# A change to a kernel

A Trainium2 kernel in raw Bass. Each change is traced through the code before it is run; then its result is given, and at the end why.

## The inputs

From the reference program:

~~~python
kernel_name = 'mk_xattn_ffn_d2_seqx_r8_19fb0f'
~~~

The reference program's inputs, by name, type and shape:

~~~text
x: float32 [16, 128, 256]
ctx_2048: float32 [16, 128, 256]
L0_ffn_base_w: float32 [256, 256]
L0_ffn_base_b: float32 [256]
L0_ffn_router_w: float32 [8, 256]
L0_ffn_router_b: float32 [8]
L0_ffn_lora_A: float32 [8, 256, 16]
L0_ffn_lora_B: float32 [8, 16, 256]
L1_xattn_gamma: float32 []
L1_ffn_w1: float32 [1024, 256]
L1_ffn_w2: float32 [256, 1024]
L1_ffn_gamma: float32 [256]
~~~

## The kernel

This version passes the check below. Parts that the changes do not touch are left out, as marked.

~~~python
from contextlib import ExitStack
import concourse.bass as bass
from concourse import mybir
F32 = mybir.dt.float32
BF16 = mybir.dt.bfloat16
U32 = mybir.dt.uint32
I32 = mybir.dt.int32
ALU = mybir.AluOpType
ACT = mybir.ActivationFunctionType
AX = mybir.AxisListType
NB = 16
P = 128
D = 256
DH = 16
H0 = D // DH
H1 = P // DH
FT = D // P
NE = 8
ER = 128
NFF = D + ER + NE
HID = 1024
HT = HID // P
PARTS = 3
RUN = PARTS * DH
STK = 6 * DH
STM = STK + 2
G = 4
LN_EPS = 1e-5
RMS_EPS = 1e-6
QEPS = 1e-5
SCALE = DH ** -0.5
MASKED = -1e30
ROUND = 12582912.0
LORA_SCALE = 2.0
Q_SINGLE = (0, 0, 1)
K_SINGLE = (0, 1, 0)
LOAD, PREP, SCORE0, MID, SCORE1, LATE = 3, 2, 1, 0, -1, -2
FIRST, LAST = -PREP, NB - 1 - LATE
W_ITERATIONS = (0, 1)
LOOP = (1 - LATE, NB - LOAD)
X_GROUPS = ((0, 1), (1, 2), (2, 4), (4, NB))
S_ORDER = [SCORE0] * (H0 // G) + [SCORE1] * H1
ST_ORDER = [MID] * (H0 // G) + [LATE] * H1
T_MAX1, T_MAX0, T_XH1, T_Q0, T_GATED, T_BACK = range(6)
T_ORDER = [LATE, SCORE0, MID, PREP, MID, LATE]
UT_ORDER = [MID, LATE]
def active(t, offset):
    return not isinstance(t, int) or 0 <= t + offset < NB
def ordinal(order, n, t):
    start = t if isinstance(t, int) else LOOP[0]
    before = sum(active(u, o) for u in range(FIRST, start) for o in order)
    here = sum(active(t, o) for o in order[:n])
    return before + here if isinstance(t, int) else (t - LOOP[0]) * len(order) + before + here
class Steps:
    def __init__(self, engine, sem, b, per):
        self.engine, self.sem, self.at = engine, sem, b * per
    def done(self, instruction):
        instruction.then_inc(self.sem, 1)
        self.at = self.at + 1
        return self
    def wait(self):
        self.engine.wait_ge(self.sem, self.at)
def head_column(h):
    return (h % H1) * FT + h // H1
def column_head(c):
    return (c % FT) * H1 + c // FT
def program(nc, x, kv, w_ff, base_b, router_b, lora_b, attn_gamma, w1, w2, mlp_gamma, out):
    with ExitStack() as ctx:
        def sb(name, shape, dt=F32):
            return ctx.enter_context(nc.sbuf_tensor(name, shape, dt))
        def bank(name, shape, dt=F32):
            return ctx.enter_context(nc.psum_tensor(name, shape, dt))
        def sem(name):
            return ctx.enter_context(nc.semaphore(name))
        k_parts = nc.dram_tensor("k_parts", [NB, 2, P, PARTS * D], BF16, kind="Internal").ap()
        q0_parts = nc.dram_tensor("q0_parts", [NB, P, PARTS * D], BF16, kind="Internal").ap()
        q1_parts = nc.dram_tensor("q1_parts", [NB, P, PARTS * D], BF16, kind="Internal").ap()
# ... lines 78 to 96 left out
        w_mean = sb("w_mean", [P, 2])
# ... lines 98 to 147 left out
        xh1_t = sb("xh1_t", [P, FT, P])
# ... lines 149 to 152 left out
        gap = sb("gap", [P, 1])
        e2 = sb("e2", [P, 1])
# ... lines 155 to 163 left out
        stats3 = sb("stats3", [P, 6])
        mv3 = sb("mv3", [P, 2])
        rms_in = sb("rms_in", [P, 1])
        rms = sb("rms", [P, 1])
        xn = sb("xn", [P, D])
        amax = sb("amax", [P, 2])
        amax_c = sb("amax_c", [P, 2])
        arec = sb("arec", [P, 2])
        qscale = sb("qscale", [P, 2])
        dequant = sb("dequant", [P, 2])
# ... lines 174 to 176 left out
        hid = sb("hid", [P, HID])
        hr = sb("hr", [P, HID])
        hq = sb("hq", [P, HID], BF16)
# ... lines 180 to 184 left out
        ps_t = bank("ps_t", [P, 512])
# ... lines 186 to 226 left out
        t_read = sem("t_read")
# ... lines 228 to 234 left out
        xh1_turned = sem("xh1_turned")
        ff_ready = sem("ff_ready")
        router_step = sem("router_step")
        e2_ready = sem("e2_ready")
# ... lines 239 to 245 left out
        rms_step = sem("rms_step")
# ... lines 247 to 249 left out
        gelu_done = sem("gelu_done")
        hr_ready = sem("hr_ready")
        hq_turned = sem("hq_turned")
        y_ready = sem("y_ready")
        stored = sem("stored")
        in_step = sem("in_step")
        out_step = sem("out_step")
        w_step = sem("w_step")
        STREAM_DONE = sum(active(u, o) for u in range(FIRST, LAST + 1) for o in T_ORDER)
        block = ctx.enter_context(nc.Block())
        def stream(b):
            return xs[:, b * D:(b + 1) * D] if isinstance(b, int) else xs[:, bass.ts(b, D)]
        def iterations(engine, body):
            for t in range(FIRST, LOOP[0]):
                body(t, t % 2)
            with engine.Fori(0, (LOOP[1] - LOOP[0]) // 2) as turn:
                body(turn * 2 + LOOP[0], LOOP[0] % 2)
                body(turn * 2 + (LOOP[0] + 1), (LOOP[0] + 1) % 2)
            for t in range(LOOP[1], LAST + 1):
                body(t, t % 2)
        def plain(engine):
            engine.sem_inc(waited, 1)
        def run_rows(parts):
            return bass.AP(parts.tensor, parts.offset, [[D, RUN], [DH * PARTS * D, H1], [1, D]])
        def single_rows(parts, part):
            return bass.AP(parts.tensor, parts.offset + part * D,
                           [[PARTS * D, DH], [DH * PARTS * D, H1], [1, D]])
# ... lines 277 to 283 left out
        def _(sp):
            def load_kv(b):
                sp.wait_ge(k_split_step, b * 4)
                sp.wait_ge(v0_placed, b)
                sp.dma_start(kv_in[:, :, :], kv[b]).then_inc(kv_landed, 16)
            def load_v1(b):
                sp.wait_ge(v1_placed, b)
                sp.dma_start(v1_in[:, :], kv[b, :, 0, :]).then_inc(v1_landed, 16)
            def store_k(b):
                sp.wait_ge(k_split_step, b * 4 + 4)
                sp.dma_start(k_parts[b].rearrange("l p c -> p l c"),
                             k_split[:, :, :, :].rearrange("p l t c -> p l (t c)")).then_inc(k_parts_out, 16)
            def store_q0(t):
                b = t + PREP
                sp.wait_ge(t_read, ordinal(T_ORDER, T_Q0, t) + 1)
                sp.dma_start(q0_parts[b], q0_t[:, :, :].rearrange("p t c -> p (t c)")).then_inc(q0_parts_out, 16)
            def store_q1(b):
                sp.wait_ge(ln2_step, b * 8 + 8)
                sp.dma_start(q1_parts[b], q1_split[:, :, :].rearrange("p t c -> p (t c)")).then_inc(q1_parts_out, 16)
            def load_stacks0(b, odd):
                if not (isinstance(b, int) and b < 2):
                    sp.wait_ge(pv0_done, b - 1)
                sp.wait_ge(k_parts_out, b * 16 + 16)
                load_stack(sp, k0, odd, k_parts[b, 0], [PARTS - 1 - n for n in K_SINGLE], k0_landed)
                sp.wait_ge(q0_parts_out, b * 16 + 16)
                load_stack(sp, q0, odd, q0_parts[b], Q_SINGLE, q0_landed)
            def load_k1(b, odd):
                if not (isinstance(b, int) and b < 2):
                    sp.wait_ge(pv1_done, b - 1)
                load_stack(sp, k1, odd, k_parts[b, 1], [PARTS - 1 - n for n in K_SINGLE], k1_landed)
            def load_q1(b, odd):
                sp.wait_ge(q1_parts_out, b * 16 + 16)
                load_stack(sp, q1, odd, q1_parts[b], Q_SINGLE, q1_landed)
            def max0_rows(t, odd):
                sp.wait_ge(t_read, ordinal(T_ORDER, T_MAX0, t) + 1)
                for n in range(2):
                    sp.dma_start(q0[STK + n:STK + n + 1, odd, :].rearrange("r (c q) -> r c q", c=H0),
                                 max0_t[n * H0:(n + 1) * H0, :]).then_inc(max0_landed, 16)
            def max1_rows(t, odd):
                sp.wait_ge(t_read, ordinal(T_ORDER, T_MAX1, t) + 1)
                for n in range(2):
                    sp.dma_start(q1[STK + n:STK + n + 1, odd, :].rearrange("r (h q) -> r h q", h=H1),
# ... lines 326 to 330 left out
            for dst, src in ((wff_sb[:, :, :], w_ff.rearrange("(k p) n -> p k n", p=P)),
# ... lines 332 to 335 left out
                             (mlp_gamma_all[:, :], mlp_gamma.partition_broadcast(P))):
                sp.dma_start(dst, src).then_inc(weights_in, 16)
            def body(t, odd):
                if active(t, LATE):
                    max1_rows(t, (odd + LATE) % 2)
                if active(t, SCORE1):
                    store_q1(t + SCORE1)
                    load_k1(t + SCORE1, (odd + SCORE1) % 2)
                    load_q1(t + SCORE1, (odd + SCORE1) % 2)
                if active(t, SCORE0):
                    max0_rows(t, (odd + SCORE0) % 2)
                if active(t, SCORE1):
                    load_v1(t + SCORE1)
                if active(t, PREP):
                    store_k(t + PREP)
                if active(t, LOAD):
                    load_kv(t + LOAD)
                if active(t, PREP):
                    store_q0(t)
                    load_stacks0(t + PREP, (odd + PREP) % 2)
                if isinstance(t, int) and t == FIRST:
                    sp.dma_start(w1_sb[:, :].rearrange("p (k n) -> p k n", k=FT),
                                 w1.rearrange("(k p) n -> p k n", p=P)).then_inc(mlp_weights_in, 16)
                    sp.dma_start(w2_sb[:, :].rearrange("p (k n) -> p k n", k=HT),
                                 w2.rearrange("(k p) n -> p k n", p=P)).then_inc(mlp_weights_in, 16)
            iterations(sp, body)
            with sp.Fori(0, NB) as b:
                sp.wait_ge(out_step, b * 8 + 8)
                sp.dma_start(out[b], y[:, :]).then_inc(stored, 16)
            sp.wait_ge(stored, NB * 16)
        @block.gpsimd
        def _(pool):
            for tile, value in ((ident, 0.0), (ident_bf, 0.0), (mask_q, 0.0), (mask_k, 0.0)):
                pool.memset(tile[:], value).then_inc(masks_zeroed, 1)
# ... lines 370 to 389 left out
            def split_k_high(b):
# ... lines 391 to 393 left out
                plain(pool)
                step.done(pool.tensor_scalar(k_split[:, :, 2, :], kv_in[:, :, :], 1.0, None, ALU.mult)).wait()
                step.done(pool.tensor_tensor(k_rest[:, :, :], kv_in[:, :, :], k_split[:, :, 2, :], ALU.subtract))
            def split_k_mid(b):
# ... lines 398 to 407 left out
            def place_v0(b, odd):
# ... lines 409 to 412 left out
                pool.tensor_scalar(v0[:, odd, :, 0:DH], kv_in[:, 1, :].rearrange("p (h d) -> p h d", d=DH), 1.0, None,
                                   ALU.mult).then_inc(v0_placed, 1)
            def place_v1(b):
                pool.wait_ge(v1_landed, b * 16 + 16)
                pool.wait_ge(pv1_done, b)
                plain(pool)
                pool.tensor_scalar(v1[:, :, 0:DH], v1_in[:, :].rearrange("p (h d) -> p h d", d=DH), 1.0, None,
                                   ALU.mult).then_inc(v1_placed, 1)
            def rstd(b, per, ln_step, after, mv, var, out_, sem_, steps):
                pool.wait_ge(ln_step, b * per + after)
                step = Steps(pool, sem_, b, steps)
                plain(pool)
                step.done(pool.tensor_scalar(var[:, :], mv[:, 1:2], LN_EPS, None, ALU.add)).wait()
                step.done(pool.tensor_tensor(out_[:, :], var[:, :], neg_half[:, :], ALU.pow))
                return step
            def mid(b):
# ... lines 429 to 432 left out
                step.done(pool.tensor_tensor(x1b[:, :], x1[:, :], base_b_all[:, :], ALU.add))
            def body(t, odd):
                if active(t, PREP):
                    split_k_high(t + PREP)
                    rstd(t + PREP, 7, ln0_step, 2, mv0, var0, rstd0, rstd0_step, 2)
                    split_k_mid(t + PREP)
                if active(t, MID):
                    mid(t + MID)
                if active(t, PREP):
                    split_k_low(t + PREP)
                    place_v0(t + PREP, (odd + PREP) % 2)
                if active(t, MID):
                    rstd(t + MID, 8, ln2_step, 3, mv2, var2, rstd2, rstd2_step, 2)
                if active(t, SCORE1):
                    place_v1(t + SCORE1)
            iterations(pool, body)
            with pool.Fori(0, NB) as b:
                pool.wait_ge(in_step, b * 10 + 2)
                step = Steps(pool, rms_step, b, 2)
                plain(pool)
                step.done(pool.tensor_scalar(rms_in[:, :], mv3[:, 1:2], 1.0 + RMS_EPS, LN_EPS * RMS_EPS, ALU.mult,
                                             ALU.add)).wait()
                step.done(pool.tensor_tensor(rms[:, :], rms_in[:, :], neg_half[:, :], ALU.pow))
        @block.tensor
        def _(pe):
            pe.wait_ge(consts_ready, 11)
            def take_t(use, t):
                n = ordinal(T_ORDER, use, t)
                if not (isinstance(n, int) and n == 0):
                    pe.wait_ge(t_read, n)
            def take_ut(use, t):
                n = ordinal(UT_ORDER, use, t)
                if not (isinstance(n, int) and n == 0):
                    pe.wait_ge(ut_read, n)
            def take_s(use, t, order, freed):
                n = ordinal(order, use, t)
                if not (isinstance(n, int) and n < 2):
                    pe.wait_ge(freed, n - 1)
# ... lines 471 to 481 left out
            def scores1_t(t, odd, h):
                b = t + LATE
                odd = (odd + LATE) % 2
                if h == 0:
                    pe.wait_ge(max1_landed, b * 32 + 32)
                take_s(H0 // G + h, t, ST_ORDER, st_exped)
                for f in range(FT):
                    last = pe.matmul(ps_st[h % 2][:, f * D:(f + 1) * D], k1[0:STM, odd, h * D + f * P:h * D + (f + 1) * P],
                                     q1[0:STM, odd, h * D:(h + 1) * D], start=(f == 0), stop=True, skip_group_check=True)
                last.then_inc(st_ready, 1)
# ... lines 492 to 519 left out
            def pv0(t, odd, g):
                b = t + MID
                if g == 0:
                    pe.wait_ge(v0_placed, b + 1)
                    pe.wait_ge(u0_copied, b)
                    if not (isinstance(t, int) and t + LATE - 1 < 0):
                        pe.wait_ge(u1_copied, t + LATE)
                pe.wait_ge(st_exped, ordinal(ST_ORDER, g, t) + 1)
                for j in range(G):
# ... lines 529 to 574 left out
            def turn_max0(t):
                b = t + SCORE0
                pe.wait_ge(max0_step, b * 2 + 2)
                take_t(T_MAX0, t)
                pe.transpose(ps_t_h[0:2 * H0, 0, :], max0_split[:, :, :].rearrange("p s h -> p (s h)"),
                             ident_bf[:, :]).then_inc(max0_turned, 1)
            def moe(t):
                b = t + MID
                pe.wait_ge(ln1_step, b * 5 + 5)
                take_t(T_XH1, t)
                for f in range(FT):
                    last = pe.transpose(ps_t[:, f * P:(f + 1) * P], xh1[:, f * P:(f + 1) * P], ident[:, :])
                last.then_inc(xh1_turned, 1)
                pe.wait_ge(t_read, ordinal(T_ORDER, T_XH1, t) + 1)
                pe.wait_ge(ut_read, ordinal(UT_ORDER, 0, t) + 1)
                pe.wait_ge(ln2_step, b * 8)
                if isinstance(b, int) and b == 0:
                    pe.wait_ge(weights_in, 6 * 16)
                    pe.wait_ge(w_step, 3)
                for f in range(FT):
                    last = pe.matmul(ps_ut[:, 0:NFF - D], xh1_t[:, f, :], wff_sb[:, f, D:NFF], start=(f == 0),
                                     stop=(f == FT - 1), skip_group_check=True)
                last.then_inc(ff_ready, 1)
                for f in range(FT):
                    pe.matmul(ps_ff[:, 0:D], xh1_t[:, f, :], wff_sb[:, f, 0:D], start=(f == 0), stop=False,
                              skip_group_check=True)
            def turn_gated(t):
                b = t + MID
                pe.wait_ge(router_step, b * 12 + 12)
                take_t(T_GATED, t)
                pe.transpose(ps_t[:, 0:P], gated[:, :], ident[:, :]).then_inc(gated_turned, 1)
            def lora(t):
                pe.wait_ge(t_read, ordinal(T_ORDER, T_GATED, t) + 1)
                pe.matmul(ps_ff[:, 0:D], gated_t[:, :], lora_b_sb[:, :], start=False, stop=True,
                          skip_group_check=True).then_inc(lora_done, 1)
            def turn_q0(t):
                b = t + PREP
# ... lines 612 to 625 left out
            def body(t, odd):
# ... lines 627 to 645 left out
                    turn_u0(t)
                if first:
                    scores0(t, odd, 3)
                for h in range(G):
                    if late:
                        scores1_t(t, odd, h)
                if first:
                    turn_max0(t)
                if mid_:
                    moe(t)
                if late:
                    scores1_t(t, odd, G)
                if active(t, PREP):
                    turn_q0(t)
                for h in range(2):
                    if second:
# ... lines 662 to 687 left out
                    scores1(t, odd, 7)
                if isinstance(t, int) and t == FIRST + 1:
                    pe.wait_ge(w_step, 2)
                    pe.matmul(ps_ff[:, 0:2], ones[:, :], w_sum[:, :], start=True, stop=True).then_inc(w_total, 1)
            iterations(pe, body)
            def turn_input(b):
                pe.wait_ge(in_step, b * 10 + 9)
                for f in range(FT):
                    last = pe.transpose(ps_t_h[:, f, :], xq[:, f * P:(f + 1) * P], ident_bf[:, :])
                last.then_inc(xq_turned, 1)
            def up(b):
                pe.wait_ge(in_step, b * 10 + 10)
                pe.wait_ge(gelu_done, b * 2)
                for n in range(2):
                    for f in range(FT):
                        last = pe.matmul(ps_st[n][:, :], xq_t[:, f, :], w1_q[:, f, n * 512:(n + 1) * 512],
                                         start=(f == 0), stop=(f == FT - 1))
                    last.then_inc(hid_ready, 1)
            def turn_hidden(b):
                pe.wait_ge(out_step, b * 8 + 6)
                for k in range(HT):
                    last = pe.transpose(ps_ut_bf[:, k, :], hq[:, k * P:(k + 1) * P], ident_bf[:, :])
                last.then_inc(hq_turned, 1)
            def down(b):
                pe.wait_ge(out_step, b * 8 + 7)
                for k in range(HT):
                    last = pe.matmul(ps_ff[:, 0:D], hq_t[:, k, :], w2_q[:, k, :], start=(k == 0), stop=(k == HT - 1))
                last.then_inc(y_ready, 1)
            def mlp(b):
                turn_hidden(b)
                turn_input(b + 1)
                down(b)
                up(b + 1)
            pe.wait_ge(t_read, STREAM_DONE)
            pe.wait_ge(wq_step, 4)
            turn_input(0)
            up(0)
            with pe.Fori(0, NB - 1) as b:
                mlp(b)
            turn_hidden(NB - 1)
            down(NB - 1)
        @block.scalar
        def _(act):
            def exp0(t, g):
                b = t + MID
                if g == 0:
                    act.wait_ge(pv0_done, b)
                act.wait_ge(st_ready, ordinal(ST_ORDER, g, t) + 1)
                act.activation(p0[:, g, :], ps_st[g % 2][:, :], ACT.Exp, scale=SCALE).then_inc(st_exped, 1)
            def exp1(t, h):
                b = t + LATE
                if h == 0:
                    act.wait_ge(pv1_done, b)
                act.wait_ge(st_ready, ordinal(ST_ORDER, H0 // G + h, t) + 1)
                act.activation(p1[:, h, :], ps_st[h % 2][:, :], ACT.Exp, scale=SCALE).then_inc(st_exped, 1)
            def round_weight(n, w):
                act.wait_ge(w_step, 5)
                act.activation(w[:, :], w[:, :], ACT.Identity, scale=w_scale[:, n:n + 1],
                               bias=round_all[:, :]).then_inc(w_rounded, 1)
            def body(t, odd):
                late, mid_ = active(t, LATE), active(t, MID)
                b, bl = t + MID, t + LATE
                if mid_:
                    exp0(t, 0)
                    exp0(t, 1)
                    exp0(t, 2)
                if late:
                    act.wait_ge(max1_turned, bl + 1)
                    act.wait_ge(max1_landed, bl * 32)
                    act.copy(max1_t[:, :, :], ps_t_h[0:2 * H1, 0:FT, :]).then_inc(t_read, 1)
                if mid_:
                    exp0(t, 3)
                    act.wait_ge(pv0_done, b + 1)
                    act.wait_ge(ut0_turned, b)
                    act.copy(u0[:, :, :].rearrange("p g q -> p (g q)"), ps_u[:, :]).then_inc(u0_copied, 1)
                if late:
                    for h in range(G):
                        exp1(t, h)
                if active(t, SCORE0):
                    act.wait_ge(max0_turned, t + SCORE0 + 1)
                    act.wait_ge(max0_landed, (t + SCORE0) * 32)
                    act.copy(max0_t[:, :], ps_t_h[0:2 * H0, 0, :]).then_inc(t_read, 1)
                if mid_:
                    act.wait_ge(xh1_turned, b + 1)
                    act.copy(xh1_t[:, :, :].rearrange("p f q -> p (f q)"), ps_t[:, 0:D]).then_inc(t_read, 1)
                if late:
                    exp1(t, G)
                if mid_:
                    act.wait_ge(router_step, b * 12 + 3)
                    act.activation(e2[:, :], gap[:, :], ACT.Exp).then_inc(e2_ready, 1)
                if active(t, PREP):
                    act.wait_ge(q0_turned, t + PREP + 1)
                    act.wait_ge(q0_parts_out, (t + PREP) * 16)
                    act.copy(q0_t[:, :, :].rearrange("p t c -> p (t c)"), ps_t_bf[:, 0:PARTS * D]).then_inc(t_read, 1)
                if late:
                    exp1(t, G + 1)
                    exp1(t, G + 2)
                if mid_:
                    act.wait_ge(gated_turned, b + 1)
                    act.copy(gated_t[:, :], ps_t[:, 0:P]).then_inc(t_read, 1)
                if late:
                    exp1(t, G + 3)
                    act.wait_ge(pv1_done, bl + 1)
                    act.wait_ge(ut1_turned, bl)
                    act.copy(u1[:, :, :].rearrange("p g q -> p (g q)"), ps_u[:, :]).then_inc(u1_copied, 1)
                if isinstance(t, int) and t in W_ITERATIONS:
                    n = W_ITERATIONS.index(t)
                    round_weight(n, (w1_sb, w2_sb)[n])
            iterations(act, body)
            def round_input(b):
                act.wait_ge(in_step, b * 10 + 8)
                act.activation(xr[:, :], xn[:, :], ACT.Identity, scale=qscale[:, 0:1], bias=round_all[:, :]).then_inc(xr_ready, 1)
            def gelu(b):
                for n in range(2):
                    act.wait_ge(hid_ready, b * 2 + n + 1)
                    act.activation(hid[:, n * 512:(n + 1) * 512], ps_st[n][:, :], ACT.Gelu,
                                   scale=dequant[:, 0:1]).then_inc(gelu_done, 1)
            def round_hidden(b):
                act.wait_ge(out_step, b * 8 + 4)
                act.activation(hr[:, :], hid[:, :], ACT.Identity, scale=qscale[:, 1:2], bias=round_all[:, :]).then_inc(hr_ready, 1)
            def mlp(b):
                round_hidden(b)
                round_input(b + 1)
                gelu(b + 1)
            act.wait_ge(t_read, STREAM_DONE)
            round_input(0)
            gelu(0)
            with act.Fori(0, NB - 1) as b:
                mlp(b)
            round_hidden(NB - 1)
        @block.vector
        def _(dve):
            def row_stats(step, src, stats, mv):
                plain(dve)
                step.done(dve.bn_stats(stats[:, :], src)).wait()
                plain(dve)
                step.done(dve.bn_aggr(mv[:, :], stats[:, :]))
            def split_q(step, xh, rest, split):
                step.done(dve.tensor_copy(split[:, 0, :], xh[:, :])).wait()
                step.done(dve.tensor_tensor(rest[:, :], xh[:, :], split[:, 0, :], ALU.subtract)).wait()
                step.done(dve.tensor_copy(split[:, 1, :], rest[:, :])).wait()
                step.done(dve.tensor_tensor(split[:, 2, :], rest[:, :], split[:, 1, :], ALU.subtract))
            def normalise(out_, src, mv, rstd):
                return dve.tensor_scalar(out_[:, :], src, mv[:, 0:1], rstd[:, :], ALU.subtract, ALU.mult)
            def prep0_stats(b):
                group = next(i for i, (_, end) in enumerate(X_GROUPS) if b < end) if isinstance(b, int) else -1
                dve.wait_ge(x_landed[group], 16)
                row_stats(Steps(dve, ln0_step, b, 7), stream(b), stats0, mv0)
            def prep0(b):
# ... lines 837 to 839 left out
                dve.wait_ge(q0_turned, b)
                step.done(normalise(xh0, stream(b), mv0, rstd0)).wait()
                split_q(step, xh0, rest0, q0_split)
            def maxima(t, order, use, out_, src):
                dve.wait_ge(s_ready, ordinal(order, use, t) + 1)
                dve.tensor_reduce(out_, src, AX.X, ALU.max, negate=True).then_inc(s_reduced, 1)
            def split_max(step, top_, high, low):
                step.done(dve.tensor_copy(high, top_)).wait()
                step.done(dve.tensor_tensor(low, top_, high, ALU.subtract))
            def maxima0(t, g):
                maxima(t, S_ORDER, g, max0[:, g * G:(g + 1) * G], ps_s[g % 2][:, :].rearrange("p (j k) -> p j k", j=G))
            def maxima1(t, h):
                maxima(t, S_ORDER, H0 // G + h, max1[:, :, h], ps_s[h % 2][:, :].rearrange("p (f k) -> p f k", f=FT))
# ... lines 853 to 862 left out
            def attention0_out(t):
# ... lines 864 to 866 left out
                ut = ps_ut[:, :].rearrange("p (c w) -> p c w", c=H0)
                step.done(dve.reciprocal(rz0[:, :], ut[:, :, DH])).wait()
                dve.tensor_tensor(a0[:, :].rearrange("p (f h d) -> p h f d", f=FT, d=DH),
                                  ps_ut[:, :].rearrange("p (h f w) -> p h f w", h=H1, f=FT)[:, :, :, 0:DH],
                                  rz0[:, :].rearrange("p (h f) -> p h f", f=FT).unsqueeze(3).broadcast_to([P, H1, FT, DH]),
                                  ALU.mult).then_inc(ut_read, 1)
                dve.wait_ge(ut_read, ordinal(UT_ORDER, 0, t) + 1)
                dve.wait_ge(rstd1_step, b * 3)
                step.done(dve.tensor_tensor(x1[:, :], a0[:, :], stream(b), ALU.add)).wait()
                row_stats(step, x1[:, :], stats1, mv1)
            def ln1(b):
                step = Steps(dve, ln1_step, b, 5)
                step.at = step.at + 4
                dve.wait_ge(rstd1_step, b * 3 + 2)
                dve.wait_ge(xh1_turned, b)
                step.done(normalise(xh1, x1[:, :], mv1, rstd1))
            def router(b):
# ... lines 884 to 889 left out
                plain(dve)
                step.done(dve.max(top[:, :], logits[:, :])).wait()
                step.done(dve.tensor_tensor(gap[:, :], top[:, 1:2], top[:, 0:1], ALU.subtract))
                plain(dve)
# ... lines 894 to 925 left out
            def attention1_out(t):
# ... lines 927 to 929 left out
                ut = ps_ut[:, :].rearrange("p (c w) -> p c w", c=FT * H1)
                step.done(dve.reciprocal(rz1[:, :], ut[:, :, DH])).wait()
                step.done(dve.tensor_scalar(rzg1[:, :], rz1[:, :], attn_gamma_all[:, 0:1], None, ALU.mult)).wait()
                dve.tensor_tensor(a1[:, :, :].rearrange("p f (h d) -> p (f h) d", d=DH), ut[:, :, 0:DH],
                                  rzg1[:, :].unsqueeze(2).broadcast_to([P, FT * H1, DH]), ALU.mult).then_inc(ut_read, 1)
            def stream_out(t):
                b = t + LATE
                dve.wait_ge(back_turned, b + 1)
                here = stream(b)
                dve.tensor_tensor(here, ps_t[:, 0:D], here, ALU.add).then_inc(t_read, 1)
            def weight_scales():
                step = Steps(dve, w_step, 0, 5)
# ... lines 942 to 944 left out
                dve.wait_ge(w_total, 1)
                step.done(dve.tensor_scalar(w_mean[:, :], ps_ff[:, 0:2], 1.0 / (D * HID), QEPS, ALU.mult, ALU.max)).wait()
                step.done(dve.reciprocal(w_scale[:, :], w_mean[:, :]))
                step.done(dve.memset(round_all[:, :], ROUND))
            def clip_weight(n, w_q, w):
                step = Steps(dve, wq_step, n, 2)
                flat = w_q[:, :, :].rearrange("p k n -> p (k n)")
                dve.wait_ge(w_rounded, n + 1)
                step.done(dve.tensor_scalar(flat, w[:, :], ROUND, 1.0, ALU.subtract, ALU.min)).wait()
                step.done(dve.tensor_scalar(flat, flat, -1.0, None, ALU.max))
            def body(t, odd):
                late, mid_, first, second = active(t, LATE), active(t, MID), active(t, SCORE0), active(t, SCORE1)
                if second:
                    ln2(t + SCORE1)
                if active(t, PREP):
                    prep0_stats(t + PREP)
                if first:
                    maxima0(t, 0)
                    maxima0(t, 1)
                    maxima0(t, 2)
                if mid_:
                    attention0_out(t)
                if first:
                    maxima0(t, 3)
                    split_max0(t)
                if mid_:
                    ln1(t + MID)
                if active(t, PREP):
                    prep0(t + PREP)
                if mid_:
                    router(t + MID)
                    route(t + MID)
                if second:
                    maxima1(t, 0)
                    maxima1(t, 1)
                if mid_:
                    moe_out(t + MID)
                if second:
                    maxima1(t, 2)
                    maxima1(t, 3)
                    maxima1(t, 4)
                if late:
                    attention1_out(t)
                if second:
                    maxima1(t, 5)
                    maxima1(t, 6)
                    maxima1(t, 7)
                    split_max1(t)
                if late:
                    stream_out(t)
                if isinstance(t, int) and t == FIRST + 1:
                    weight_scales()
                if isinstance(t, int) and t in W_ITERATIONS:
                    n = W_ITERATIONS.index(t)
                    clip_weight(n, (w1_q, w2_q)[n], (w1_sb, w2_sb)[n])
            iterations(dve, body)
            def quant_scales(step, n, src, row_scale, weight_scale):
                step.done(dve.tensor_reduce(amax[:, n:n + 1], src, AX.X, ALU.max, apply_absolute_value=True)).wait()
                if row_scale is None:
                    step.done(dve.tensor_scalar(amax_c[:, n:n + 1], amax[:, n:n + 1], QEPS, None, ALU.max)).wait()
                else:
                    step.done(dve.tensor_scalar(amax_c[:, n:n + 1], amax[:, n:n + 1], row_scale, QEPS, ALU.mult,
                                                ALU.max)).wait()
                step.done(dve.reciprocal(arec[:, n:n + 1], amax_c[:, n:n + 1])).wait()
                if row_scale is None:
                    step.done(dve.tensor_scalar(qscale[:, n:n + 1], arec[:, n:n + 1], 127.0, None, ALU.mult))
                else:
                    step.done(dve.tensor_scalar(qscale[:, n:n + 1], arec[:, n:n + 1], 127.0, row_scale, ALU.mult, ALU.mult))
                step.done(dve.tensor_scalar(dequant[:, n:n + 1], amax_c[:, n:n + 1], weight_scale, 1.0 / 127.0,
                                            ALU.mult, ALU.mult))
            def scale_input(b):
                step = Steps(dve, in_step, b, 10)
                row_stats(step, stream(b), stats3, mv3)
                step.wait()
                step.done(dve.scalar_tensor_tensor(out=xn[:, :], in0=stream(b), scalar=mv3[:, 0:1], in1=mlp_gamma_all[:, :],
                                                   op0=ALU.subtract, op1=ALU.mult)).wait()
                dve.wait_ge(gelu_done, b * 2)
                dve.wait_ge(rms_step, b * 2 + 2)
                quant_scales(step, 0, xn[:, :], rms[:, :], w_mean[:, 0:1])
            def quant_input(b):
                step = Steps(dve, in_step, b, 10)
                step.at = step.at + 8
                dve.wait_ge(xr_ready, b + 1)
                step.done(dve.tensor_scalar(xq[:, :], xr[:, :], ROUND, 127.0, ALU.subtract, ALU.min))
            def copy_input(b):
                step = Steps(dve, in_step, b, 10)
                step.at = step.at + 9
                dve.wait_ge(xq_turned, b + 1)
                step.done(dve.tensor_scalar(xq_t[:, :, :].rearrange("p f q -> p (f q)"), ps_t_bf[:, 0:D], -128.0, None, ALU.max))
            def scale_hidden(b):
                dve.wait_ge(gelu_done, b * 2 + 2)
                quant_scales(Steps(dve, out_step, b, 8), 1, hid[:, :], None, w_mean[:, 1:2])
            def quant_hidden(b):
                step = Steps(dve, out_step, b, 8)
                step.at = step.at + 5
                dve.wait_ge(hr_ready, b + 1)
                step.done(dve.tensor_scalar(hq[:, :], hr[:, :], ROUND, 127.0, ALU.subtract, ALU.min))
            def copy_hidden(b):
                step = Steps(dve, out_step, b, 8)
                step.at = step.at + 6
                dve.wait_ge(hq_turned, b + 1)
                step.done(dve.tensor_scalar(hq_t[:, :, :].rearrange("p k q -> p (k q)"),
                                            ps_ut_bf.rearrange("p k q -> p (k q)"), -128.0, None, ALU.max))
            def add_output(b):
                step = Steps(dve, out_step, b, 8)
                step.at = step.at + 7
                dve.wait_ge(y_ready, b + 1)
                dve.wait_ge(stored, b * 16)
                step.done(dve.scalar_tensor_tensor(out=y[:, :], in0=ps_ff[:, 0:D], scalar=dequant[:, 1:2], in1=stream(b),
                                                   op0=ALU.mult, op1=ALU.add))
            def mlp(b):
                scale_hidden(b)
                scale_input(b + 1)
                quant_hidden(b)
                quant_input(b + 1)
                copy_hidden(b)
                copy_input(b + 1)
                add_output(b)
            dve.wait_ge(t_read, STREAM_DONE)
            scale_input(0)
            quant_input(0)
            copy_input(0)
            with dve.Fori(0, NB - 1) as b:
                mlp(b)
            scale_hidden(NB - 1)
            quant_hidden(NB - 1)
            copy_hidden(NB - 1)
            add_output(NB - 1)
def kernel(**inputs):
    import numpy as np
    import concourse.bacc as bacc
    from concourse.bass_utils import run_bass_kernel_spmd
    a = {k: np.asarray(v) for k, v in inputs.items()}
    c = a["ctx_2048"]
    turned = c.reshape(NB, P, FT, P).transpose(0, 3, 2, 1).reshape(NB, P, D)
    lora_a = a["L0_ffn_lora_A"].transpose(1, 0, 2).reshape(D, ER)
    arrays = {
        "x": a["x"],
        "kv": np.stack([turned, c], axis=2),
        "w_ff": np.concatenate([a["L0_ffn_base_w"].T, lora_a, a["L0_ffn_router_w"].T], axis=1),
        "base_b": a["L0_ffn_base_b"],
        "router_b": a["L0_ffn_router_b"],
        "lora_b": a["L0_ffn_lora_B"].reshape(ER, D),
        "attn_gamma": a["L1_xattn_gamma"].reshape(1),
        "w1": a["L1_ffn_w1"].T,
        "w2": a["L1_ffn_w2"].T,
        "mlp_gamma": a["L1_ffn_gamma"],
    }
    nc = bacc.Bacc("TRN2", target_bir_lowering=False, num_devices=1)
    aps = {}
    for name, v in arrays.items():
        arrays[name] = v = np.ascontiguousarray(v)
        aps[name] = nc.dram_tensor(f"in_{name}", v.shape, mybir.dt.from_np(v.dtype), kind="ExternalInput").ap()
    out = nc.dram_tensor("out", (NB, P, D), F32, kind="ExternalOutput").ap()
    program(nc, out=out, **aps)
    r = run_bass_kernel_spmd(nc, [{f"in_{k}": v for k, v in arrays.items()}], core_ids=[0])
    return r.results[0]["out"]
~~~

## The check

Each version is built for the chip and then run in the instruction-level simulator with its race detector on. The run must end, and the outputs must be finite and agree with the reference within bounds. A version can fail by a data race, a semaphore race, a deadlock, NaN or inf, wrong values, a read of memory that it has not written, or a refusal by the build. The simulator fills memory that was never written with NaN and refuses most reads of bytes that still belong to an earlier tile.

## Change 1, to the kernel above

~~~diff
--- before.py
+++ after.py
@@ -39,10 +39,13 @@
 W_ITERATIONS = (0, 1)
 LOOP = (1 - LATE, NB - LOAD)
 X_GROUPS = ((0, 1), (1, 2), (2, 4), (4, NB))
+SCALE_IN, UP, HIDDEN, DOWN = 2, 1, 0, -1
+MLP_FIRST, MLP_LAST = -SCALE_IN, NB - 1 - DOWN
+MLP_LOOP = (1 - DOWN, NB - SCALE_IN)
 S_ORDER = [SCORE0] * (H0 // G) + [SCORE1] * H1
 ST_ORDER = [MID] * (H0 // G) + [LATE] * H1
-T_MAX1, T_MAX0, T_XH1, T_Q0, T_GATED, T_BACK = range(6)
-T_ORDER = [LATE, SCORE0, MID, PREP, MID, LATE]
+T_MAX1, T_XH1, T_MAX0, T_Q0, T_GATED, T_BACK = range(6)
+T_ORDER = [LATE, MID, SCORE0, PREP, MID, LATE]
 UT_ORDER = [MID, LATE]
 def active(t, offset):
     return not isinstance(t, int) or 0 <= t + offset < NB
@@ -253,7 +256,10 @@
         y_ready = sem("y_ready")
         stored = sem("stored")
         in_step = sem("in_step")
-        out_step = sem("out_step")
+        xq_step = sem("xq_step")
+        hid_step = sem("hid_step")
+        hq_ready = sem("hq_ready")
+        down_step = sem("down_step")
         w_step = sem("w_step")
         STREAM_DONE = sum(active(u, o) for u in range(FIRST, LAST + 1) for o in T_ORDER)
         block = ctx.enter_context(nc.Block())
@@ -267,6 +273,13 @@
                 body(turn * 2 + (LOOP[0] + 1), (LOOP[0] + 1) % 2)
             for t in range(LOOP[1], LAST + 1):
                 body(t, t % 2)
+        def mlp_iterations(engine, body):
+            for t in range(MLP_FIRST, MLP_LOOP[0]):
+                body(t)
+            with engine.Fori(*MLP_LOOP) as t:
+                body(t)
+            for t in range(MLP_LOOP[1], MLP_LAST + 1):
+                body(t)
         def plain(engine):
             engine.sem_inc(waited, 1)
         def run_rows(parts):
@@ -342,14 +355,14 @@
                     store_q1(t + SCORE1)
                     load_k1(t + SCORE1, (odd + SCORE1) % 2)
                     load_q1(t + SCORE1, (odd + SCORE1) % 2)
-                if active(t, SCORE0):
-                    max0_rows(t, (odd + SCORE0) % 2)
                 if active(t, SCORE1):
                     load_v1(t + SCORE1)
                 if active(t, PREP):
                     store_k(t + PREP)
                 if active(t, LOAD):
                     load_kv(t + LOAD)
+                if active(t, SCORE0):
+                    max0_rows(t, (odd + SCORE0) % 2)
                 if active(t, PREP):
                     store_q0(t)
                     load_stacks0(t + PREP, (odd + PREP) % 2)
@@ -360,7 +373,7 @@
                                  w2.rearrange("(k p) n -> p k n", p=P)).then_inc(mlp_weights_in, 16)
             iterations(sp, body)
             with sp.Fori(0, NB) as b:
-                sp.wait_ge(out_step, b * 8 + 8)
+                sp.wait_ge(down_step, b * 2 + 2)
                 sp.dma_start(out[b], y[:, :]).then_inc(stored, 16)
             sp.wait_ge(stored, NB * 16)
         @block.gpsimd
@@ -447,7 +460,7 @@
                     place_v1(t + SCORE1)
             iterations(pool, body)
             with pool.Fori(0, NB) as b:
-                pool.wait_ge(in_step, b * 10 + 2)
+                pool.wait_ge(in_step, b * 8 + 2)
                 step = Steps(pool, rms_step, b, 2)
                 plain(pool)
                 step.done(pool.tensor_scalar(rms_in[:, :], mv3[:, 1:2], 1.0 + RMS_EPS, LN_EPS * RMS_EPS, ALU.mult,
@@ -649,10 +662,10 @@
                 for h in range(G):
                     if late:
                         scores1_t(t, odd, h)
+                if mid_:
+                    moe(t)
                 if first:
                     turn_max0(t)
-                if mid_:
-                    moe(t)
                 if late:
                     scores1_t(t, odd, G)
                 if active(t, PREP):
@@ -691,12 +704,12 @@
                     pe.matmul(ps_ff[:, 0:2], ones[:, :], w_sum[:, :], start=True, stop=True).then_inc(w_total, 1)
             iterations(pe, body)
             def turn_input(b):
-                pe.wait_ge(in_step, b * 10 + 9)
+                pe.wait_ge(xq_step, b * 2 + 1)
                 for f in range(FT):
                     last = pe.transpose(ps_t_h[:, f, :], xq[:, f * P:(f + 1) * P], ident_bf[:, :])
                 last.then_inc(xq_turned, 1)
             def up(b):
-                pe.wait_ge(in_step, b * 10 + 10)
+                pe.wait_ge(xq_step, b * 2 + 2)
                 pe.wait_ge(gelu_done, b * 2)
                 for n in range(2):
                     for f in range(FT):
@@ -704,28 +717,27 @@
                                          start=(f == 0), stop=(f == FT - 1))
                     last.then_inc(hid_ready, 1)
             def turn_hidden(b):
-                pe.wait_ge(out_step, b * 8 + 6)
+                pe.wait_ge(hq_ready, b + 1)
                 for k in range(HT):
                     last = pe.transpose(ps_ut_bf[:, k, :], hq[:, k * P:(k + 1) * P], ident_bf[:, :])
                 last.then_inc(hq_turned, 1)
             def down(b):
-                pe.wait_ge(out_step, b * 8 + 7)
+                pe.wait_ge(down_step, b * 2 + 1)
                 for k in range(HT):
                     last = pe.matmul(ps_ff[:, 0:D], hq_t[:, k, :], w2_q[:, k, :], start=(k == 0), stop=(k == HT - 1))
                 last.then_inc(y_ready, 1)
-            def mlp(b):
-                turn_hidden(b)
-                turn_input(b + 1)
-                down(b)
-                up(b + 1)
+            def mlp(t):
+                if active(t, UP):
+                    turn_input(t + UP)
+                if active(t, DOWN):
+                    down(t + DOWN)
+                if active(t, UP):
+                    up(t + UP)
+                if active(t, HIDDEN):
+                    turn_hidden(t + HIDDEN)
             pe.wait_ge(t_read, STREAM_DONE)
             pe.wait_ge(wq_step, 4)
-            turn_input(0)
-            up(0)
-            with pe.Fori(0, NB - 1) as b:
-                mlp(b)
-            turn_hidden(NB - 1)
-            down(NB - 1)
+            mlp_iterations(pe, mlp)
         @block.scalar
         def _(act):
             def exp0(t, g):
@@ -763,18 +775,17 @@
                 if late:
                     for h in range(G):
                         exp1(t, h)
+                if mid_:
+                    act.wait_ge(xh1_turned, b + 1)
+                    act.copy(xh1_t[:, :, :].rearrange("p f q -> p (f q)"), ps_t[:, 0:D]).then_inc(t_read, 1)
+                    act.wait_ge(router_step, b * 12 + 3)
+                    act.activation(e2[:, :], gap[:, :], ACT.Exp).then_inc(e2_ready, 1)
                 if active(t, SCORE0):
                     act.wait_ge(max0_turned, t + SCORE0 + 1)
                     act.wait_ge(max0_landed, (t + SCORE0) * 32)
                     act.copy(max0_t[:, :], ps_t_h[0:2 * H0, 0, :]).then_inc(t_read, 1)
-                if mid_:
-                    act.wait_ge(xh1_turned, b + 1)
-                    act.copy(xh1_t[:, :, :].rearrange("p f q -> p (f q)"), ps_t[:, 0:D]).then_inc(t_read, 1)
                 if late:
                     exp1(t, G)
-                if mid_:
-                    act.wait_ge(router_step, b * 12 + 3)
-                    act.activation(e2[:, :], gap[:, :], ACT.Exp).then_inc(e2_ready, 1)
                 if active(t, PREP):
                     act.wait_ge(q0_turned, t + PREP + 1)
                     act.wait_ge(q0_parts_out, (t + PREP) * 16)
@@ -795,26 +806,27 @@
                     round_weight(n, (w1_sb, w2_sb)[n])
             iterations(act, body)
             def round_input(b):
-                act.wait_ge(in_step, b * 10 + 8)
+                act.wait_ge(in_step, b * 8 + 7)
                 act.activation(xr[:, :], xn[:, :], ACT.Identity, scale=qscale[:, 0:1], bias=round_all[:, :]).then_inc(xr_ready, 1)
             def gelu(b):
+                act.wait_ge(hr_ready, b)
+                act.wait_ge(in_step, b * 8 + 8)
                 for n in range(2):
                     act.wait_ge(hid_ready, b * 2 + n + 1)
                     act.activation(hid[:, n * 512:(n + 1) * 512], ps_st[n][:, :], ACT.Gelu,
                                    scale=dequant[:, 0:1]).then_inc(gelu_done, 1)
             def round_hidden(b):
-                act.wait_ge(out_step, b * 8 + 4)
+                act.wait_ge(hid_step, b * 5 + 4)
                 act.activation(hr[:, :], hid[:, :], ACT.Identity, scale=qscale[:, 1:2], bias=round_all[:, :]).then_inc(hr_ready, 1)
-            def mlp(b):
-                round_hidden(b)
-                round_input(b + 1)
-                gelu(b + 1)
+            def mlp(t):
+                if active(t, HIDDEN):
+                    round_hidden(t + HIDDEN)
+                if active(t, UP):
+                    gelu(t + UP)
+                if active(t, SCALE_IN):
+                    round_input(t + SCALE_IN)
             act.wait_ge(t_read, STREAM_DONE)
-            round_input(0)
-            gelu(0)
-            with act.Fori(0, NB - 1) as b:
-                mlp(b)
-            round_hidden(NB - 1)
+            mlp_iterations(act, mlp)
         @block.vector
         def _(dve):
             def row_stats(step, src, stats, mv):
@@ -998,78 +1010,86 @@
                     n = W_ITERATIONS.index(t)
                     clip_weight(n, (w1_q, w2_q)[n], (w1_sb, w2_sb)[n])
             iterations(dve, body)
-            def quant_scales(step, n, src, row_scale, weight_scale):
-                step.done(dve.tensor_reduce(amax[:, n:n + 1], src, AX.X, ALU.max, apply_absolute_value=True)).wait()
-                if row_scale is None:
-                    step.done(dve.tensor_scalar(amax_c[:, n:n + 1], amax[:, n:n + 1], QEPS, None, ALU.max)).wait()
-                else:
-                    step.done(dve.tensor_scalar(amax_c[:, n:n + 1], amax[:, n:n + 1], row_scale, QEPS, ALU.mult,
-                                                ALU.max)).wait()
-                step.done(dve.reciprocal(arec[:, n:n + 1], amax_c[:, n:n + 1])).wait()
-                if row_scale is None:
-                    step.done(dve.tensor_scalar(qscale[:, n:n + 1], arec[:, n:n + 1], 127.0, None, ALU.mult))
-                else:
-                    step.done(dve.tensor_scalar(qscale[:, n:n + 1], arec[:, n:n + 1], 127.0, row_scale, ALU.mult, ALU.mult))
-                step.done(dve.tensor_scalar(dequant[:, n:n + 1], amax_c[:, n:n + 1], weight_scale, 1.0 / 127.0,
-                                            ALU.mult, ALU.mult))
-            def scale_input(b):
-                step = Steps(dve, in_step, b, 10)
-                row_stats(step, stream(b), stats3, mv3)
+            def scale_input_stats(b):
+                row_stats(Steps(dve, in_step, b, 8), stream(b), stats3, mv3)
+            def scale_input_max(b):
+                step = Steps(dve, in_step, b, 8)
+                step.at = step.at + 2
                 step.wait()
                 step.done(dve.scalar_tensor_tensor(out=xn[:, :], in0=stream(b), scalar=mv3[:, 0:1], in1=mlp_gamma_all[:, :],
                                                    op0=ALU.subtract, op1=ALU.mult)).wait()
+                step.done(dve.tensor_reduce(amax[:, 0:1], xn[:, :], AX.X, ALU.max, apply_absolute_value=True))
+            def scale_input(b):
+                step = Steps(dve, in_step, b, 8)
+                step.at = step.at + 4
+                step.wait()
+                dve.wait_ge(rms_step, b * 2 + 2)
+                step.done(dve.tensor_scalar(amax_c[:, 0:1], amax[:, 0:1], rms[:, :], QEPS, ALU.mult, ALU.max)).wait()
+                step.done(dve.reciprocal(arec[:, 0:1], amax_c[:, 0:1])).wait()
+                step.done(dve.tensor_scalar(qscale[:, 0:1], arec[:, 0:1], 127.0, rms[:, :], ALU.mult, ALU.mult))
                 dve.wait_ge(gelu_done, b * 2)
-                dve.wait_ge(rms_step, b * 2 + 2)
-                quant_scales(step, 0, xn[:, :], rms[:, :], w_mean[:, 0:1])
+                step.done(dve.tensor_scalar(dequant[:, 0:1], amax_c[:, 0:1], w_mean[:, 0:1], 1.0 / 127.0, ALU.mult, ALU.mult))
             def quant_input(b):
-                step = Steps(dve, in_step, b, 10)
-                step.at = step.at + 8
+                step = Steps(dve, xq_step, b, 2)
                 dve.wait_ge(xr_ready, b + 1)
                 step.done(dve.tensor_scalar(xq[:, :], xr[:, :], ROUND, 127.0, ALU.subtract, ALU.min))
             def copy_input(b):
-                step = Steps(dve, in_step, b, 10)
-                step.at = step.at + 9
+                step = Steps(dve, xq_step, b, 2)
+                step.at = step.at + 1
                 dve.wait_ge(xq_turned, b + 1)
                 step.done(dve.tensor_scalar(xq_t[:, :, :].rearrange("p f q -> p (f q)"), ps_t_bf[:, 0:D], -128.0, None, ALU.max))
             def scale_hidden(b):
+                step = Steps(dve, hid_step, b, 5)
                 dve.wait_ge(gelu_done, b * 2 + 2)
-                quant_scales(Steps(dve, out_step, b, 8), 1, hid[:, :], None, w_mean[:, 1:2])
+                dve.wait_ge(hid_step, b * 5)
+                step.done(dve.tensor_reduce(amax[:, 1:2], hid[:, :], AX.X, ALU.max, apply_absolute_value=True)).wait()
+                step.done(dve.tensor_scalar(amax_c[:, 1:2], amax[:, 1:2], QEPS, None, ALU.max)).wait()
+                step.done(dve.reciprocal(arec[:, 1:2], amax_c[:, 1:2])).wait()
+                step.done(dve.tensor_scalar(qscale[:, 1:2], arec[:, 1:2], 127.0, None, ALU.mult))
             def quant_hidden(b):
-                step = Steps(dve, out_step, b, 8)
-                step.at = step.at + 5
                 dve.wait_ge(hr_ready, b + 1)
-                step.done(dve.tensor_scalar(hq[:, :], hr[:, :], ROUND, 127.0, ALU.subtract, ALU.min))
+                dve.tensor_scalar(hq[:, :], hr[:, :], ROUND, 127.0, ALU.subtract, ALU.min).then_inc(hq_ready, 1)
+            def dequant_hidden(b):
+                step = Steps(dve, hid_step, b, 5)
+                dve.wait_ge(down_step, b * 2)
+                step.at = step.at + 4
+                step.done(dve.tensor_scalar(dequant[:, 1:2], amax_c[:, 1:2], w_mean[:, 1:2], 1.0 / 127.0, ALU.mult, ALU.mult))
             def copy_hidden(b):
-                step = Steps(dve, out_step, b, 8)
-                step.at = step.at + 6
+                step = Steps(dve, down_step, b, 2)
                 dve.wait_ge(hq_turned, b + 1)
                 step.done(dve.tensor_scalar(hq_t[:, :, :].rearrange("p k q -> p (k q)"),
                                             ps_ut_bf.rearrange("p k q -> p (k q)"), -128.0, None, ALU.max))
             def add_output(b):
-                step = Steps(dve, out_step, b, 8)
-                step.at = step.at + 7
+                step = Steps(dve, down_step, b, 2)
+                step.at = step.at + 1
                 dve.wait_ge(y_ready, b + 1)
+                dve.wait_ge(hid_step, b * 5 + 5)
                 dve.wait_ge(stored, b * 16)
                 step.done(dve.scalar_tensor_tensor(out=y[:, :], in0=ps_ff[:, 0:D], scalar=dequant[:, 1:2], in1=stream(b),
                                                    op0=ALU.mult, op1=ALU.add))
-            def mlp(b):
-                scale_hidden(b)
-                scale_input(b + 1)
-                quant_hidden(b)
-                quant_input(b + 1)
-                copy_hidden(b)
-                copy_input(b + 1)
-                add_output(b)
+            def mlp(t):
+                if active(t, HIDDEN):
+                    scale_hidden(t + HIDDEN)
+                if active(t, UP):
+                    quant_input(t + UP)
+                if active(t, DOWN):
+                    copy_hidden(t + DOWN)
+                if active(t, SCALE_IN):
+                    scale_input_stats(t + SCALE_IN)
+                if active(t, UP):
+                    copy_input(t + UP)
+                if active(t, SCALE_IN):
+                    scale_input_max(t + SCALE_IN)
+                if active(t, HIDDEN):
+                    quant_hidden(t + HIDDEN)
+                if active(t, DOWN):
+                    add_output(t + DOWN)
+                if active(t, HIDDEN):
+                    dequant_hidden(t + HIDDEN)
+                if active(t, SCALE_IN):
+                    scale_input(t + SCALE_IN)
             dve.wait_ge(t_read, STREAM_DONE)
-            scale_input(0)
-            quant_input(0)
-            copy_input(0)
-            with dve.Fori(0, NB - 1) as b:
-                mlp(b)
-            scale_hidden(NB - 1)
-            quant_hidden(NB - 1)
-            copy_hidden(NB - 1)
-            add_output(NB - 1)
+            mlp_iterations(dve, mlp)
 def kernel(**inputs):
     import numpy as np
     import concourse.bacc as bacc
~~~

### Trace

1. Hunks, in order.
- Constants: `SCALE_IN, UP, HIDDEN, DOWN = 2, 1, 0, -1`, `MLP_LOOP`; `T_XH1` and `T_MAX0` swap (indices 1 and 2), as do their `T_ORDER` entries.
- Semaphores: `out_step` goes; `xq_step`, `hid_step`, `hq_ready`, `down_step` come. `mlp_iterations` is new.
- SP: `max0_rows` moves behind `load_v1`, `store_k`, `load_kv`; the output store waits on `down_step`.
- Pool: `in_step` period 8.
- PE: `moe` before `turn_max0`; MLP order `turn_input, down, up, turn_hidden`.
- ACT: xh1 copy and `e2` ahead of the max0 copy; `gelu` gains two waits; MLP reordered.
- DVE: `quant_scales` and old `scale_input` split into pieces; MLP reordered.

2. Ring of `ps_t`. The `t_read` order must match on all engines. PE issues max1, xh1 (`moe`), max0, q0, gated, back; ACT copies max1, xh1, max0, q0, gated; DVE adds back. `T_ORDER` is now `[LATE, MID, SCORE0, PREP, MID, LATE]`, the same order. At t=-1, only SCORE0 and PREP are active: max0 gets ordinal 1 (after q0 of t=-2), q0 gets 2. At t=0, MID opens: xh1 is 3, max0 4, q0 5, gated 6. `take_t` holds each transpose for the preceding read, so bank reuse is ordered.

3. Can the stream deadlock now? ACT waits for `router_step, b * 12 + 3` before copying max0. The router's input is `ff_ready`, raised in `moe`, which PE issues before `turn_max0`. `moe` needs `ln1_step`, `ut_read` and the xh1 copy, and ACT has made that copy. `turn_max0` needs `max0_step`, which DVE makes before `ln1`. `scores1_t(t, odd, G)` is behind both on PE, `exp1(t, G)` behind both on ACT. The printed waits form no ring; the first lines of `router` and `prep0` are left out.

4. SP move. `store_k` waits for pool's `split_k_low(t+2)`, which follows `mid(t)`; `load_kv(t+3)` waits for `v0_placed` t+3, that is `place_v0(t+2)`. These may depend on attention of stream t, whose max0 rows were loaded at t-1. The rows now delayed belong to t+1, used on the next trip. `max0_t` is rewritten only after `max0_landed, (t + SCORE0) * 32`. That stays ordered. Bodies of `mid` and `place_v0` are partly left out.

5. Moved buffers: `xh1_t` is overwritten after `xh1_turned`, raised by PE transposes that follow the previous `moe` matmuls; the Trainium skill on TensorE says matmuls start and complete in program order. `e2` keeps its gate.

6. MLP range: trips -2..1 unrolled, Fori 2..13, then 14..16. At 13, `t + SCALE_IN` is 15; at 2, `t + DOWN` is 1. Every block index stays within 0..15, and each stage runs 16 times.

7. Counts. `in_step`: stats 1,2; xn 3, amax 4; amax_c 5, arec 6, qscale 7, dequant 8. ACT's `b * 8 + 7` covers qscale, and `b * 8 + 8` covers dequant. `hid_step`: 4 in `scale_hidden`, the fifth in `dequant_hidden`. `xq_step`: quant 1, copy 2. `down_step`: copy_hidden 1, add_output 2; SP waits b*2+2. All agree.

8. First trips for progress. t=-2: stats(0) gives 2, pool makes rms (`rms_step` 2), scale_input(0) ends at 8 (gelu wait is 0); ACT rounds input 0. t=-1: quant_input(0), turn_input(0), copy_input(0), up(0), gelu(0) with `hr_ready` 0; scale_input(1) waits `gelu_done` 2, which gelu(0) supplies. t=0: scale_hidden(0), round_hidden(0), quant_input(1), copy_input(1), quant_hidden(0), then `dequant_hidden(0)` with `down_step` 0. t=1: copy_hidden(0), down(0), add_output(0) with `hid_step` 5 already met.

9. Middle trip t=5: PE turn_input(6) after quant_input(6); down(4) needs `down_step` 9, from copy_hidden(4), whose `hq_turned` 5 came at trip 4; up(6) needs `xq_step` 14; turn_hidden(5) needs quant_hidden(5). ACT: round_hidden(5), gelu(6), round_input(7). DVE's only long wait, `gelu_done` 14, comes after all that gelu(6) needs. Last trip 16: copy_hidden(15), down(15), add_output(15); SP reaches 32. No ring appears.

10. Overwrites. `hid`: gelu(t+1) waits `hr_ready` t+1, so round_hidden(t), itself behind the reduce, has finished. `dequant[:, 0:1]`: gelu(t+1) finished by `gelu_done`. `dequant[:, 1:2]`: `down_step, b * 2` puts add_output(t-1) first. `amax_c[:, 1:2]`: `hid_step, b * 5`. `xn` and `qscale[:, 0:1]`: quant_input(t+1) waited for `xr_ready`. `qscale[:, 1:2]`: quant_hidden(t-1) waited for `hr_ready`. `hq`: copy_hidden(t-1) waited for `hq_turned`. `hq_t`: add_output waited for `y_ready`. `ps_ff`: down(t-1) waits for an increment after add_output(t-2). `ps_ut_bf`: PE passed `down_step` for copy_hidden(t-1) before turn_hidden(t). `ps_t` and `xq_t`: up waits and PE order. `mv3` and `rms`: DVE waited for `rms_step`, and pool waits for counts after qscale(b-1). `y`: `stored`.

11. `hr` is the thin one. round_hidden(t) rewrites it after `hid_step` t*5+4, while quant_hidden(t-1) increments `hq_ready`, which no one on that path awaits. Is the read finished? On DVE, add_output, dequant_hidden(t-1) and the four ops of `scale_hidden(t)` all follow it, and `scale_hidden` itself waits for dequant's completion. The Trainium skill on PSUM calls the VectorE queue strict FIFO and says engine-attached updates fire on completion; the VectorE text has the next op start as the pipe empties. An increment five ops later therefore follows the read. `xr` is safer: copy_input's `xq_turned` wait chains back to quant_input.

12. Same-engine reads after writes: `step.wait()` at +2 and +4 reinstates the waits lost by splitting; `qscale` precedes `dequant`, which does not read it; dequant_hidden's `amax_c` was waited at 2. No new operand shape or dtype appears.

13. Weighing: no printed line yields a cycle, missing count or unguarded reuse. The riskiest access is the rewrite of `hr`, closed by `act.wait_ge(hid_step, b * 5 + 4)` over DVE's in-order queue. The forecast is a pass, with some doubt for the left-out lines.

Verdict before the run: it passes the check (chance of passing: 82 in 100).

### Result

The version passed the check.

## Why change 1 passed

A near version failed with a data race:

~~~text
RaceCondition: Single-core race (core 0)
WRITE(dequant) without proper synchronization with prior op READ(dequant) which is DVE instruction #904, but this WRITE is only synchronized with DVE instructions through #901.
Prior Instruction I-4838 : DVE TensorScalarPtr wait:S[stored]>=0 out=[dt.float32@y_set:[[256, 128], [1, 256]]] in=[dt.float32@ps_ff_set:[[512, 128], [1, 256]], dt.float32@dequant_set+1:[[2, 128], [1, 1]], dt.float32@xs_set:[[4096, 128], [1, 256]]] op0=AluOpType.mult reverse0=False op1=AluOpType.add reverse1=False apply_transpose=False is_tensor_scalar_addr=False is_scalar_tensor_tensor=True is_tensor_tensor_scan=False negate_second_output=False  update:S[down_step]++1
[cut]
~~~

From that version to this one:

~~~diff
--- before.py
+++ after.py
@@ -1042,4 +1042,5 @@
                 step = Steps(dve, hid_step, b, 5)
                 dve.wait_ge(gelu_done, b * 2 + 2)
+                dve.wait_ge(hid_step, b * 5)
                 step.done(dve.tensor_reduce(amax[:, 1:2], hid[:, :], AX.X, ALU.max, apply_absolute_value=True)).wait()
                 step.done(dve.tensor_scalar(amax_c[:, 1:2], amax[:, 1:2], QEPS, None, ALU.max)).wait()
@@ -1051,4 +1052,5 @@
             def dequant_hidden(b):
                 step = Steps(dve, hid_step, b, 5)
+                dve.wait_ge(down_step, b * 2)
                 step.at = step.at + 4
                 step.done(dve.tensor_scalar(dequant[:, 1:2], amax_c[:, 1:2], w_mean[:, 1:2], 1.0 / 127.0, ALU.mult, ALU.mult))
~~~

The change splits the old `out_step` into `hid_step`, `hq_ready` and `down_step`. In the earlier kernel one counter covered both: the first `.wait()` of the next block's `quant_scales` needed `b * 8 + 1`, so it already included the previous `add_output`. In the new order DVE issues `scale_hidden(b)` before `add_output(b - 1)`, so the `hid_step` counts that `scale_hidden(b)` waits for say nothing about `add_output(b - 1)`.

`dequant_hidden(b)` rewrites `dequant[:, 1:2]`, which `add_output(b - 1)` read just before it on the same engine. The line that keeps this right is `dve.wait_ge(down_step, b * 2)`: count `b * 2` is met only when `add_output(b - 1)` has completed.

The near version lacked that line. Its message names the read: DVE #904, taking `dequant_set+1` and `ps_ff`, waiting `S[stored]>=0` and updating `down_step`, which is `add_output(0)`. The write, "only synchronized with DVE instructions through #901", is not named; likely it is `dequant_hidden(1)`, the next printed DVE operation.

The deciding rule comes from the message: queue order on VectorE does not count as order for a rewrite after a read; a semaphore wait does. The Trainium skill describes VectorE as strict FIFO with a pipeline flush between ops, but warns that the flush does not secure a same-engine read after a write. For this write after a read it gives no measurement, and a chip run is not run.

The trace in hindsight. The forecast was right. Step 10 decided it: "`dequant[:, 1:2]`: `down_step, b * 2` puts add_output(t-1) first", the pair to which the near version's message points, though it names only the read. One step is false. Step 11 says "An increment five ops later": from `quant_hidden(t-1)` to the qscale op of `scale_hidden(t)`, a middle trip has ten DVE ops: `add_output`, `dequant_hidden`, four in `scale_input`, four in `scale_hidden`; trip 15 has six. Its conclusion stands. Step 13 ranks `hr` riskiest, where the near run points at `dequant`. Steps 3 and 4 left doubts about unprinted bodies; the pass settles them for the simulator.

To carry over. When one step counter is split into several, list every buffer whose reuse the old shared count ordered, same-engine rewrites included, and find the new wait that shows the reader complete.
